# A change to a kernel

A Trainium2 kernel in raw Bass. Each change is traced through the code before it is run; then its result is given, and at the end why.

## The inputs

The reference program's inputs, by name, type and shape:

~~~text
x: float32 [3125, 160]
src: int32 [53125]
dst: int32 [53125]
edge_attr_16: float32 [53125, 16]
edge_attr_3: float32 [53125, 3]
edge_attr_4: float32 [53125, 4]
edge_attr_64: float32 [53125, 64]
edge_attr_8: float32 [53125, 8]
node_vec1: float32 [3125, 1]
L0_gnn_W_skip0: float32 [64, 96]
L0_gnn_W_skip1: float32 [32, 32]
L0_gnn_W_nl0: float32 [64, 64]
L0_gnn_W_nl1: float32 [32, 32]
L0_gnn_W_fc1: float32 [64, 64]
L0_gnn_W_fc2: float32 [64, 224]
L0_gnn_W_out_s: float32 [96, 96]
L0_gnn_W_out_v: float32 [128, 32]
L1_gnn_W_sc_s: float32 [64, 64]
L1_gnn_W_sc_v: float32 [32, 32]
L1_gnn_W1_s: float32 [64, 64]
L1_gnn_W1_v: float32 [32, 32]
L1_gnn_W2_s: float32 [96, 64]
L1_gnn_W2_v: float32 [96, 32]
L1_gnn_W3: float32 [96, 1]
L1_gnn_fcW1: float32 [8, 64]
L1_gnn_fcW2: float32 [64, 192]
L2_gnn_gamma_s: float32 [64]
L2_gnn_beta_s: float32 [64]
L2_gnn_gamma_v: float32 [32]
L2_gnn_Ws_src: float32 [64, 64]
L2_gnn_Wv_src: float32 [32, 32]
L2_gnn_Ws_dst: float32 [64, 64]
L2_gnn_Wv_dst: float32 [32, 32]
L2_gnn_W_rbf: float32 [16, 224]
L2_gnn_W_alpha: float32 [96, 64]
L2_gnn_alpha_dot: float32 [1, 4, 16]
L2_gnn_Ws_val: float32 [96, 64]
L2_gnn_Wv_val: float32 [128, 32]
L2_gnn_Wg: float32 [64, 32]
L2_gnn_w2_ss: float32 [64]
L2_gnn_w2_sv: float32 [64]
L2_gnn_w2_vs: float32 [32]
L2_gnn_w2_vv0: float32 [32]
L2_gnn_w2_vv1: float32 [32]
L2_gnn_Ws_vlin: float32 [96, 64]
L2_gnn_Wv_vlin: float32 [128, 32]
L2_gnn_Wps: float32 [64, 64]
L2_gnn_Wpv: float32 [32, 32]
L3_gnn_Wfc1: float32 [16, 64]
L3_gnn_Wfc2: float32 [64, 192]
L3_gnn_Wsc0: float32 [64, 64]
L3_gnn_Wsc1: float32 [32, 32]
L3_gnn_Wl1_0: float32 [64, 64]
L3_gnn_Wl1_1: float32 [32, 32]
L3_gnn_Wl2_s: float32 [96, 64]
L3_gnn_Wl2_v: float32 [96, 32]
L3_gnn_Wa: float32 [96, 1]
~~~

## The kernel

This version passes the check below. Parts that the changes do not touch are left out, as marked.

~~~python
from contextlib import ExitStack, contextmanager
import numpy as np
import concourse.bass as bass
from concourse import mybir
F32 = mybir.dt.float32
BF16 = mybir.dt.bfloat16
I32 = mybir.dt.int32
ALU = mybir.AluOpType
ACT = mybir.ActivationFunctionType
AX = mybir.AxisListType
P = 128
N, E = 3125, 53125
CS, CV = 64, 32
D = CS + 3 * CV
NT = -(-N // P)
# ... lines 16 to 19 left out
OCT = 8
TURNS = CHUNKS // OCT
HI = NT + 1
G = 4
SLOT = P * G
SLOTS = (E + NT * (SLOT - 1)) // SLOT
# ... lines 26 to 28 left out
WS, WD = 2 + 3 + 64, 2 + 4 + 8 + 16
PAIRS = SLOTS // 2
# ... lines 31 to 35 left out
class Steps:
    def __init__(self, eng, sem, before=0, per_turn=0, turn=0):
        self.eng, self.sem, self.n, self.per_turn = eng, sem, 0, per_turn
        self.base = turn * per_turn + before
    def did(self, ins):
        ins.then_inc(self.sem, 1)
        self.n += 1
        return self.n
    def wait(self, n):
        self.eng.wait_ge(self.sem, self.base + n)
    def then(self, ins):
        self.wait(self.did(ins))
    def end(self):
        assert not self.per_turn or self.n == self.per_turn, (self.n, self.per_turn)
def settle(eng, passed):
    eng.sem_inc(passed, 1)
# ... lines 52 to 60 left out
def spread(ap, axis, count):
    a = ap.unsqueeze(axis)
    shape = list(a.shape)
    shape[axis] = count
    return a.broadcast_to(shape)
def prepare(nc, d, s):
    with signals(nc) as signal, ExitStack() as ctx:
        def sb(name, shape, dt=F32):
            return ctx.enter_context(nc.sbuf_tensor(name, shape, dt))
# ... lines 70 to 94 left out
                    sp.dma_start(view[a], fill[:, 0:per * w]).then_inc(sem["stored"], 16)
# ... lines 96 to 98 left out
                sp.dma_start(d.keyrow[k].rearrange("(r x) -> r x", x=512), krow[k][:, :]).then_inc(sem["stored"], 16)
                sp.dma_start(d.hirow[k].rearrange("(r x) -> r x", x=512), hrow[k][:, :]).then_inc(sem["stored"], 16)
                stores += 2
            sp.wait_ge(sem["stored"], 16 * stores)
# ... lines 103 to 143 left out
def count_nodes(nc, s):
    with signals(nc) as signal, ExitStack() as ctx:
        def sb(name, shape, dt=F32):
            return ctx.enter_context(nc.sbuf_tensor(name, shape, dt))
# ... lines 148 to 154 left out
        first = [sb(f"tile_first{k}", [HI, 1]) for k in range(2)]
# ... lines 156 to 163 left out
        last = [sb(f"last{k}", [P, SLOTS]) for k in range(2)]
# ... lines 165 to 169 left out
        turned = s.bank[5]
# ... lines 171 to 257 left out
def place_edges(nc, d, s):
    widths = (WS, WD)
    with signals(nc) as signal, ExitStack() as ctx:
        def sb(name, shape, dt=F32):
            return ctx.enter_context(nc.sbuf_tensor(name, shape, dt))
        krow = [sb(f"krow{k}", [P, OCT * P]) for k in range(2)]
        hrow = [sb(f"hrow{k}", [HI, OCT * P]) for k in range(2)]
        pay = [sb(f"place_pay{k}", [P, OCT, widths[k]]) for k in range(2)]
# ... lines 266 to 279 left out
        passed = signal("place_passed")
        count = [s.bank[0][0:HI, 0:P], s.bank[1][0:HI, 0:P]]
# ... lines 282 to 296 left out
                                 ).then_inc(sem["pay_in", k], 16)
# ... lines 298 to 308 left out
        def _(pe):
            for k in range(2):
                pe.matmul(count[k], s.ident[0:HI, 0:HI], s.start[k][:, :], start=True, stop=False,
                          skip_group_check=True).then_inc(sem["count_added", k], 1)
            with pe.Fori(0, TURNS) as t:
                for c in range(OCT):
                    for k in range(2):
# ... lines 316 to 323 left out
                        pe.matmul(count[k], hot_hi[k][:, c, :], hot_lo[k][:, c, :], start=False, stop=False,
                                  skip_group_check=True).then_inc(sem["count_added", k], 1)
# ... lines 326 to 357 left out
                    dve.wait_ge(sem["pay_in", k], (t + 1) * 16)
# ... lines 359 to 375 left out
def outer_steps(dve, st, out, xs, xv, y, y0, w, tmp, cross, fresh):
    per = 128 if cross else 96
    comp = [out[:, :, 96 + per * i:96 + per * (i + 1)] for i in range(3)]
    vec = out[:, :, 96:96 + 3 * per].rearrange("p g (i c) -> p g i c", i=3)
    spread_y = lambda lo, hi, n: spread(y[:, :, lo:hi], 3, n)
    dots = tmp.dots
    st.did(dve.tensor_tensor(dots, xv[:, :, 0:3], spread_y(0, 3, CV), ALU.mult))
    if cross:
        st.did(dve.tensor_tensor(tmp.left, xv[:, :, 1:4], spread_y(2, 5, CV), ALU.mult))
        st.did(dve.tensor_tensor(tmp.right, xv[:, :, 2:5], spread_y(1, 4, CV), ALU.mult))
    if y0 is not None:
        xs0 = tmp.xs0 if w is not None else out[:, :, 0:CS]
        xv0 = tmp.xv0 if w is not None else vec[:, :, :, CS:CS + CV]
        st.did(dve.tensor_tensor(xs0, xs, spread(y0, 2, CS), ALU.mult))
        a = st.did(dve.tensor_tensor(xv0, xv[:, :, 0:3], spread(spread(y0, 2, 3), 3, CV), ALU.mult))
    else:
        xs0, xv0 = xs, xv[:, :, 0:3]
    st.wait(st.n)
    st.did(dve.tensor_tensor(tmp.sum2, dots[:, :, 0], dots[:, :, 1], ALU.add))
    if cross:
        target = tmp.left if w is not None else vec[:, :, :, 96:128]
        st.did(dve.tensor_tensor(target, tmp.left, tmp.right, ALU.subtract))
    st.wait(st.n)
    st.did(dve.tensor_tensor(tmp.dot if w is not None else out[:, :, CS:CS + CV], tmp.sum2, dots[:, :, 2], ALU.add))
    if w is None:
        st.did(dve.tensor_tensor(vec[:, :, :, 0:CS], spread(xs, 2, 3), spread_y(0, 3, CS), ALU.mult))
        st.wait(st.n)
        return
    fresh()
    st.did(dve.tensor_tensor(tmp.ws, w[:, :, CS:2 * CS], xs, ALU.mult))
    st.did(dve.tensor_tensor(out[:, :, 0:CS], w[:, :, 0:CS], xs0, ALU.mult))
    st.did(dve.tensor_tensor(vec[:, :, :, CS:CS + CV], spread(w[:, :, 128:160], 2, 3), xv0, ALU.mult))
    if cross:
        st.did(dve.tensor_tensor(vec[:, :, :, 96:128], spread(w[:, :, 192:224], 2, 3), tmp.left, ALU.mult))
    st.wait(st.n)
    st.did(dve.tensor_tensor(out[:, :, CS:CS + CV], w[:, :, 160:192], tmp.dot, ALU.mult))
    st.did(dve.tensor_tensor(vec[:, :, :, 0:CS], spread(tmp.ws, 2, 3), spread_y(0, 3, CS), ALU.mult))
# ... lines 413 to 418 left out
def edge_layer(nc, s, name, k, rows, table, agg, attr, y_at, y0_at, unit, cross, w1, w2, silu_scale):
# ... lines 420 to 423 left out
    at, kk = attr
    with signals(nc) as signal, ExitStack() as ctx:
        def sb(n, shape, dt=F32):
            return ctx.enter_context(nc.sbuf_tensor(f"{name}_{n}", shape, dt))
        def sem2(n):
            return [signal(f"{name}_{n}{b}") for b in range(2)]
        pay = [sb(f"pay{b}", [P, G, w_row]) for b in range(2)]
        nodes = [sb(f"nodes{b}", [P, G, width]) for b in range(2)]
        index = [sb(f"index{b}", [P, G], I32) for b in range(2)]
        out_row = [sb(f"out_row{b}", [P, 1], I32) for b in range(2)]
        rel = [sb(f"rel{b}", [P, G]) for b in range(2)]
        y5 = [sb(f"y5{b}", [P, G, 5]) for b in range(2)]
        y0 = [sb(f"y0{b}", [P, G]) for b in range(2)]
# ... lines 437 to 444 left out
        at_in = sb("attr_t", [kk, SLOT])
# ... lines 446 to 448 left out
        pay_in, turned, at_copied, hid_made, bent_made, hid_copied, w_made = (sem2(n) for n in (
            "pay_in", "turned", "attr_copied", "hid_made", "bent_made", "hid_copied", "w_made"))
        index_steps, gathered, squared, rooted, product_steps, summed, acc_made, stored, row_copied = (
            sem2(n) for n in ("index_steps", "gathered", "squared", "rooted", "product_steps", "summed", "acc_made",
                              "stored", "row_copied"))
# ... lines 454 to 456 left out
        passed = signal(f"{name}_passed")
        w_ps = [s.pair[b][:, :].rearrange("p (g c) -> p g c", g=G) for b in range(2)]
        turn_ps, hid_ps = s.bank[4], s.bank[5]
# ... lines 460 to 499 left out
        def _(act):
            def front(b, t):
                if unit:
                    act.wait_ge(squared[b], t + 1)
                    act.activation(norm[b][:, :], norm2[b][:, :], ACT.Sqrt).then_inc(rooted[b], 1)
                act.wait_ge(turned[b], t + 1)
                act.activation(at_in[:, :], turn_ps[0:kk, :], ACT.Copy).then_inc(at_copied[b], 1)
                act.wait_ge(hid_made[b], t + 1)
                if silu_scale is None:
                    act.activation(hid[:, :], hid_ps[0:CS, :], ACT.Relu).then_inc(hid_copied[b], 1)
                else:
                    act.wait_ge(hid_copied[1 - b], t + b)
                    act.activation(bent[:, :], hid_ps[0:CS, :], ACT.Tanh, scale=silu_scale / 2).then_inc(bent_made[b], 1)
# ... lines 513 to 518 left out
        def _(pe):
            def front(b, t):
                pe.wait_ge(pay_in[b], 16 * (t + 1))
                pe.wait_ge(at_copied[1 - b], t + b)
                settle(pe, passed)
                for g in range(G):
                    mm = pe.transpose(turn_ps[0:kk, g * P:(g + 1) * P], pay[b][:, g, at:at + kk], s.ident[:, :])
                mm.then_inc(turned[b], 1)
                pe.wait_ge(at_copied[b], t + 1)
                pe.wait_ge(hid_copied[1 - b], t + b)
                settle(pe, passed)
                pe.matmul(hid_ps[0:CS, :], w1, at_in[:, :], start=True, stop=True).then_inc(hid_made[b], 1)
                pe.wait_ge(hid_copied[b], t + 1)
                pe.wait_ge(product_steps[b], PRODUCT_STEPS * t)
                for g in range(G):
                    mm = pe.matmul(w_ps[b][:, g, 0:nw], hid[:, g * P:(g + 1) * P], w2, start=True, stop=True,
                                   skip_group_check=True)
                mm.then_inc(w_made[b], 1)
            def back(b, t):
                pe.wait_ge(product_steps[b], PRODUCT_STEPS * (t + 1))
                pe.wait_ge(acc_made[b], t)
                for g in range(G):
                    mm = pe.matmul(sum_ps[b], hot[b][:, g, :], msg[b][:, g, :], start=(g == 0), stop=(g == G - 1))
                mm.then_inc(summed[b], 1)
# ... lines 543 to 552 left out
        def _(dve):
            def indices(b, t):
                cols = bass.ds(2 * t + b, 1)
                dve.wait_ge(pay_in[b], 16 * (t + 1))
                dve.wait_ge(gathered[b], 16 * G * t)
                dve.wait_ge(product_steps[b], PRODUCT_STEPS * t)
                st = Steps(dve, index_steps[b], 0, INDEX_STEPS, t)
                st.did(dve.tensor_scalar(index[b][:, :], pay[b][:, :, 1], float(N - 1), None, ALU.min))
                st.did(dve.tensor_scalar(rel[b][:, :], pay[b][:, :, 0], s.tile_key[k][:, cols], None, ALU.subtract))
                st.did(dve.tensor_copy(y5[b][:, :, 0:3], pay[b][:, :, y_at:y_at + 3]))
                st.did(dve.tensor_copy(y5[b][:, :, 3:5], pay[b][:, :, y_at:y_at + 2]))
                if y0_at is not None:
                    st.did(dve.tensor_copy(y0[b][:, :], pay[b][:, :, y0_at]))
                if unit:
                    st.did(dve.tensor_tensor(sq[b][:, :, :], pay[b][:, :, y_at:y_at + 3], pay[b][:, :, y_at:y_at + 3],
                                             ALU.mult))
                    st.wait(st.n)
                    dve.tensor_reduce(norm2[b][:, :], sq[b][:, :, :], AX.X, ALU.add).then_inc(squared[b], 1)
                st.end()
            def product(b, t):
                st = Steps(dve, product_steps[b], 0, PRODUCT_STEPS, t)
                dve.wait_ge(index_steps[b], INDEX_STEPS * (t + 1))
                dve.wait_ge(product_steps[1 - b], PRODUCT_STEPS * (t + b))
                dve.wait_ge(summed[b], t)
                st.did(dve.tensor_tensor(hot[b][:, :, :], spread(s.lane[:, :], 1, G), spread(rel[b][:, :], 2, P),
                                         ALU.is_equal))
                y = y5[b]
                if unit:
                    dve.wait_ge(rooted[b], t + 1)
                    st.then(dve.reciprocal(inv[:, :], norm[b][:, :]))
                    st.then(dve.tensor_tensor(yn[:, :, :], y5[b][:, :, :], spread(inv[:, :], 2, 5), ALU.mult))
                    y = yn
                dve.wait_ge(gathered[b], 16 * G * (t + 1))
                outer_steps(dve, st, msg[b][:, :, :], nodes[b][:, :, 0:CS],
                            nodes[b][:, :, CS:width].rearrange("p g (i c) -> p g i c", c=CV), y[:, :, :],
                            y0[b][:, :] if y0_at is not None else None, w_ps[b], tmp, cross,
                            lambda: dve.wait_ge(w_made[b], t + 1))
                st.end()
# ... lines 591 to 625 left out
def node_stage(nc, d, s, wt, layer):
    fw = {0: 480, 1: 384, 2: 164, 3: 384}.get(layer, 0)
    vw = 128 if layer == 0 else 96
    with signals(nc) as signal, ExitStack() as ctx:
        def sb(n, shape, dt=F32):
            return ctx.enter_context(nc.sbuf_tensor(f"node{layer}_{n}", shape, dt))
# ... lines 632 to 637 left out
        sig = sb("sig", [P, 96])
# ... lines 639 to 653 left out
        passed = signal(f"node{layer}_passed")
        ev = {n: signal(f"node{layer}_{n}") for n in names}
        turn_ps, x_ps, z_ps = s.bank[0], s.bank[1], s.bank[2]
# ... lines 657 to 665 left out
        def _(sp):
            with sp.Fori(0, NT) as t:
                at = sp.snap(t * P)
# ... lines 669 to 677 left out
        def _(pool):
            with pool.Fori(0, NT) as t:
                at = pool.snap(t * P)
# ... lines 681 to 694 left out
        def _(pe):
            with pe.Fori(0, NT) as t:
                if layer in (0, 1, 3):
# ... lines 698 to 700 left out
                    for i in range(3):
                        mm = pe.transpose(turn_ps[0:vw, P * (i + 1):P * (i + 2)], agg[:, 96 + vw * i:96 + vw * (i + 1)],
# ... lines 703 to 709 left out
                if layer == 0:
# ... lines 711 to 713 left out
                    for i in range(3):
                        mm = pe.matmul(conv_ps[:, 96 + CV * i:96 + CV * (i + 1)], agg_t[:, P * (i + 1):P * (i + 2)],
                                       wt["out0_v"], start=False, stop=(i == 2), skip_group_check=True)
                    mm.then_inc(ev["mixed"], 1)
                if layer in (1, 3):
# ... lines 719 to 725 left out
                    pe.matmul(conv_ps[:, D:D + 1], agg_t[0:96, 0:P], out_s[:, CS:CS + 1], start=True, stop=True,
                              skip_group_check=True).then_inc(ev["mixed"], 1)
                if layer == 2:
# ... lines 729 to 735 left out
                    pe.matmul(conv_ps[:, CS:D], agg_t[0:96, P:2 * P], wt["two_out_v"], start=True, stop=True,
                              skip_group_check=True).then_inc(ev["mixed"], 1)
                if layer < 3:
# ... lines 739 to 744 left out
                    pe.transpose(z_ps[0:96, P:2 * P], z_from[:, CS:D], s.ident[:, :]).then_inc(ev["z_turned"], 1)
# ... lines 746 to 748 left out
                    for n, (ws, wv) in enumerate(wt["tables"][layer + 1]):
                        pe.matmul(table_ps[:, D * n:D * n + CS], z_t[0:CS, 0:P], ws, start=True, stop=True,
                                  skip_group_check=True)
                        mm = pe.matmul(table_ps[:, D * n + CS:D * (n + 1)], z_t[:, P:2 * P], wv, start=True, stop=True,
                                       skip_group_check=True)
                    mm.then_inc(ev["tabled"], 1)
        @block.scalar
        def _(act):
            with act.Fori(0, NT) as t:
                if layer in (0, 1, 3):
                    act.wait_ge(ev["agg_turned"], t + 1)
                    act.activation(agg_t[0:96, 0:P], turn_ps[0:96, 0:P], ACT.Copy).then_inc(ev["agg_copied"], 1)
                    act.activation(agg_t[0:vw, P:], turn_ps[0:vw, P:], ACT.Copy).then_inc(ev["agg_copied"], 1)
                    act.wait_ge(ev["x_turned"], t + 1)
                    act.activation(x_t[0:CS, 0:P], x_ps[0:CS, 0:P], ACT.Copy).then_inc(ev["x_copied"], 1)
                    act.activation(x_t[:, P:], x_ps[0:96, P:2 * P], ACT.Copy).then_inc(ev["x_copied"], 1)
                if layer == 0:
                    act.wait_ge(ev["mixed"], t + 1)
                    act.activation(sig[:, :], conv_ps[:, 0:96], ACT.Sigmoid).then_inc(ev["sig_made"], 1)
                if layer == 1:
                    act.wait_ge(ev["sines"], 2 * (t + 1))
                    act.activation(small[:, 10:12], small[:, 8:10], ACT.Sin).then_inc(ev["sig_made"], 1)
                if layer == 2:
                    act.wait_ge(ev["agg_turned"], t + 1)
                    act.activation(agg_t[0:CS, 0:P], turn_ps[0:CS, 0:P], ACT.Copy).then_inc(ev["agg_copied"], 1)
                    act.activation(agg_t[0:96, P:2 * P], turn_ps[0:96, P:2 * P], ACT.Copy).then_inc(ev["agg_copied"], 1)
# ... lines 775 to 780 left out
                if layer < 3:
                    act.wait_ge(ev["z_turned"], t + 1)
                    act.activation(z_t[0:CS, 0:P], z_ps[0:CS, 0:P], ACT.Copy).then_inc(ev["z_copied"], 1)
                    act.activation(z_t[:, P:], z_ps[0:96, P:2 * P], ACT.Copy).then_inc(ev["z_copied"], 1)
        @block.vector
        def _(dve):
            with dve.Fori(0, NT) as t:
# ... lines 788 to 791 left out
                if layer == 0:
                    dve.wait_ge(ev["sig_made"], t + 1)
# ... lines 794 to 799 left out
                if layer in (1, 3):
                    dve.wait_ge(ev["mixed"], t + 1)
                if layer == 1:
# ... lines 803 to 810 left out
                    dve.tensor_scalar(scalar(8), scalar(2), -1.0, np.pi / 2, ALU.mult, ALU.add).then_inc(ev["sines"], 1)
                    dve.tensor_scalar(scalar(9), scalar(5), 3.1415925, -3.1415925, ALU.min, ALU.max
                                      ).then_inc(ev["sines"], 1)
                    dve.wait_ge(ev["sig_made"], t + 1)
# ... lines 815 to 828 left out
                if layer == 2:
# ... lines 830 to 832 left out
                    heads = agg[:, 0:160].rearrange("p (h c) -> p h c", h=4)
# ... lines 834 to 836 left out
                    dve.tensor_tensor(gated[:, CS:D].rearrange("p (h c) -> p h c", h=4), heads[:, :, 16:40],
                                      spread(small[:, 4:8], 2, 24), ALU.mult).then_inc(ev["sines"], 1)
                    dve.wait_ge(ev["mixed"], t + 1)
# ... lines 840 to 852 left out
                if layer == 1:
# ... lines 854 to 862 left out
                    dve.tensor_scalar(scalar(7), scalar(0), 1.0 / CV, EPS, ALU.mult, ALU.add).then_inc(ev["varied2"], 1)
# ... lines 864 to 868 left out
                    dve.tensor_tensor(z[:, 0:CS], gated[:, 0:CS], wt["beta_s"], ALU.add).then_inc(ev["z_made"], 1)
# ... lines 870 to 874 left out
                for n in range(len(tables)):
# ... lines 876 to 878 left out
                    else:
                        st.did(dve.tensor_copy(out[n][:, 0:D], src))
                        dve.tensor_copy(out[n][:, D:WRAP], src[:, CS:CS + 2 * CV]).then_inc(ev["tables_made"], 1)
                if st.n:
                    st.wait(st.n)
                st.end()
ROUND = 1.5 * 2.0 ** 23
TURN = []
_left = 2 * np.pi
for _bits in (8, 8):
    _scale = 2.0 ** (_bits - 1 - np.floor(np.log2(_left)))
    TURN.append(float(np.floor(_left * _scale) / _scale))
    _left -= TURN[-1]
TURN.append(float(_left))
NODE_STEPS = {-1: 1, 0: 6, 1: 24, 2: 7, 3: 11}
def attention_edges(nc, d, s, wt):
    k = 1
    with signals(nc) as signal, ExitStack() as ctx:
        def sb(n, shape, dt=F32):
            return ctx.enter_context(nc.sbuf_tensor(f"att_{n}", shape, dt))
        def sem(n):
            return signal(f"att_{n}")
        pay = [sb(f"pay{b}", [P, G, WD]) for b in range(2)]
        here = [sb(f"here{b}", [P, G, WRAP]) for b in range(2)]
        there = [sb(f"there{b}", [P, G, WRAP]) for b in range(2)]
        index = [sb(f"index{b}", [P, 2, G], I32) for b in range(2)]
# ... lines 905 to 934 stand in the diff
        block = ctx.enter_context(nc.Block())
        @block.sync
        def _(sp):
            def load(b, t):
# ... lines 939 to 945 stand in the diff
                to_value = values[bass.ds(j, 1)].rearrange("a p f -> (a p) f")
                to_logit = logits[bass.ds(j, 1)].rearrange("a p f -> (a p) f")
                sp.wait_ge(logit_steps[b], LOGIT * (t + 1))
                sp.dma_start(to_logit, logit[b][:, :, :].rearrange("p g w -> p (g w)")).then_inc(stored[b], 16)
                sp.wait_ge(value_made[b], t + 1)
                sp.dma_start(to_value, value[b][:, :, :].rearrange("p g w -> p (g w)")).then_inc(stored[b], 16)
            load(0, 0)
# ... lines 953 to 956 left out
                load(1, t + 1)
                store(1, t)
            store(0, PAIRS - 1)
            store(1, PAIRS - 1)
            for b in range(2):
                sp.wait_ge(stored[b], 32 * PAIRS)
# ... lines 963 to 969 stand in the diff
                    for g in range(G):
                        pool.indirect_dma_start(out=rows[:, g, :], out_offset=None, in_=table,
                                                in_offset=bass.IndirectOffsetOnAxis(ap=index[b][:, e, g:g + 1], axis=0)
                                                ).then_inc(gathered[b], 16)
            with pool.Fori(0, PAIRS) as t:
                gather(0, t)
# ... lines 976 to 1023 stand in the diff
                            pe.wait_ge(copied[b], 2 * G * t + 2 * (g - 1))
                        pe.transpose(m_ps[g % 2][0:96, 0:P], m[:, g, 0:96], s.ident[:, :])
                        for i in range(3):
                            mm = pe.transpose(m_ps[g % 2][:, P * (i + 1):P * (i + 2)], m[:, g, 96 + P * i:96 + P * (i + 1)],
# ... lines 1028 to 1093 stand in the diff
                dve.wait_ge(logit_steps[1 - b], LOGIT * (t + b))
# ... lines 1095 to 1129 stand in the diff
    with signals(nc) as signal, ExitStack() as ctx:
        def sb(n, shape, dt=F32):
            return ctx.enter_context(nc.sbuf_tensor(f"max_{n}", shape, dt))
        ak = sb("rows", [P, run, 5])
        new_key = sb("new_key", [P, run + 1])
        fwd = [sb(f"fwd{h}", [P, run]) for h in range(4)]
        bwd = [sb(f"bwd{h}", [P, run]) for h in range(4)]
# ... lines 1137 to 1139 left out
        row = {n: sb(f"row_{n}", [4, P]) for n in ("first", "last", "head", "tail", "single", "from_left", "from_right",
# ... lines 1141 to 1143 left out
        sem = {n: signal(f"max_{n}") for n in ("rows_in", "steps", "rows_made", "cols_made", "stored",
# ... lines 1145 to 1147 left out
        def _(sp):
            sp.dma_start(ak[:, :, :], d.logit.rearrange("(p r) w -> p r w", p=P)).then_inc(sem["rows_in"], 16)
            sp.wait_ge(sem["steps"], STEPS)
            sp.dma_start(d.best.rearrange("(p r) w -> p r w", p=P), best[:, :, :]).then_inc(sem["stored"], 16)
            sp.wait_ge(sem["stored"], 16)
        @block.tensor
        def _(pe):
            pe.wait_ge(sem["ends_made"], 2)
            for n in range(4):
                mm = pe.matmul(s.bank[n][0:4, 0:P], ends[:, n, :], s.ident[:, :], start=True, stop=True)
            mm.then_inc(sem["rows_made"], 1)
            pe.wait_ge(sem["moved_made"], 4)
            for n, (name, at) in enumerate((("key_left", 0), ("key_right", 1), ("in_left", 0), ("in_right", 1))):
                mm = pe.matmul(s.bank[4 + n][:, 0:4], moved[name][:, at:at + P], s.ident[0:4, 0:4], start=True, stop=True)
            mm.then_inc(sem["cols_made"], 1)
        @block.vector
        def _(dve):
            st = Steps(dve, sem["steps"])
# ... lines 1166 to 1206 left out
            for name, at, src in (("key_left", 1, "last"), ("key_right", 0, "first"), ("in_left", 1, "run_f"),
                                  ("in_right", 0, "run_b")):
                dve.tensor_copy(moved[name][:, at:at + P], row[src][:, :]).then_inc(sem["moved_made"], 1)
# ... lines 1210 to 1223 left out
def attention_sums(nc, d, s):
    k = 1
    with signals(nc) as signal, ExitStack() as ctx:
        def sb(n, shape, dt=F32):
            return ctx.enter_context(nc.sbuf_tensor(f"sum_{n}", shape, dt))
        def pair(n):
            return [signal(f"sum_{n}{b}") for b in range(2)]
        fw = D + 4
        value = [sb(f"value{b}", [P, G, D]) for b in range(2)]
        logit = [sb(f"logit{b}", [P, G, 5]) for b in range(2)]
# ... lines 1234 to 1240 left out
        loaded, lead_steps, exped, msg_steps, summed, acc_made, stored, row_copied = (pair(n) for n in (
            "loaded", "lead_steps", "exped", "msg_steps", "summed", "acc_made", "stored", "row_copied"))
        zeroed = signal("sum_zeroed")
        passed = signal("sum_passed")
# ... lines 1245 to 1260 left out
        def _(pool):
            with pool.Fori(0, PAIRS) as t:
                for b in range(2):
                    pool.wait_ge(acc_made[b], t + 1)
                    settle(pool, passed)
                    pool.indirect_dma_start(out=d.agg[2], out_offset=bass.IndirectOffsetOnAxis(ap=out_row[b][:, 0:1], axis=0),
                                            in_=acc[b][:, :], in_offset=None, bounds_check=NPAD - 1, oob_is_err=False
                                            ).then_inc(stored[b], 16)
            for b in range(2):
                pool.wait_ge(stored[b], 16 * PAIRS)
# ... lines 1271 to 1278 left out
        def _(pe):
            with pe.Fori(0, PAIRS) as t:
                for b in range(2):
                    pe.wait_ge(msg_steps[b], MSG * (t + 1))
                    pe.wait_ge(acc_made[b], t)
                    for g in range(G):
                        mm = pe.matmul(sum_ps[b], hot[b][:, g, :], msg[b][:, g, :], start=(g == 0), stop=(g == G - 1))
                    mm.then_inc(summed[b], 1)
        @block.vector
        def _(dve):
# ... lines 1289 to 1299 left out
            def weigh(b, t):
# ... lines 1301 to 1303 left out
                heads = G * 4
# ... lines 1305 to 1308 left out
            def carry(b, t):
                col = bass.ds(2 * t + b, 1)
                dve.wait_ge(summed[b], t + 1)
                dve.wait_ge(stored[b], 16 * t)
# ... lines 1313 to 1333 left out
def memory(nc, ctx):
    def sb(name, shape, dt=F32):
        return ctx.enter_context(nc.sbuf_tensor(name, shape, dt))
    s = Parts()
    s.ident, s.before, s.after, s.lane, s.ones = (sb(n, [P, P]) for n in ("ident", "before", "after", "lane_f", "ones"))
# ... lines 1339 to 1343 left out
    s.out_row = [sb(f"out_row{k}", [P, SLOTS], I32) for k in range(2)]
    s.degree = sb("degree", [P, HI])
    s.attr = sb("node_attr", [P, NT])
    s.pair = [ctx.enter_context(nc.psum_tensor(f"pair{i}", [P, 1024], F32)) for i in range(4)]
    s.bank = [s.pair[i // 2][:, i % 2 * 512:i % 2 * 512 + 512] for i in range(8)]
    return s
WEIGHTS = {
# ... lines 1351 to 1357 stand in the diff
    "hid0": (64, 64), "paths0": (64, 224), "hid1": (8, 64), "paths1": (64, 192), "hid3": (16, 64), "paths3": (64, 192),
    "val_t": (64, 96), "gate": (64, 32), "depth_s": (96, 1), "depth_v": (128, 1),
    "gamma_s": (128, 64), "beta_s": (128, 64), "gamma_v": (128, 96), "alpha_dot": (128, 64),
}
def weights(nc, ctx, d, s):
    w = {n: ctx.enter_context(nc.sbuf_tensor(f"w_{n}", list(shape), F32)) for n, shape in WEIGHTS.items()}
    conv = 1.0 / (8 * 96 ** 0.5)
# ... lines 1365 to 1374 left out
    scaled += [("first_v", 96, 128, 0, 32, 1 / ROOT2), ("depth_s", 64, 96, 0, 1, 1 / ROOT3),
               ("depth_v", 96, 128, 0, 1, 1 / ROOT2)]
    with signals(nc) as signal, ExitStack() as inner:
        loaded, steps, gated = (signal(f"weights_{n}") for n in ("loaded", "steps", "gated"))
# ... lines 1379 to 1393 left out
        def _(pe):
            pe.wait_ge(loaded, 16 * (len(WEIGHTS) + 1))
            pe.matmul(s.bank[0][0:96, 0:32], w["val_t"][:, :], w["gate"][:, :], start=True, stop=True).then_inc(gated, 1)
# ... lines 1397 to 1403 left out
            st.did(dve.tensor_copy(w["first_s"][:, 128:160], s.bank[0][0:96, 0:32]))
            st.wait(st.n)
            st.did(dve.tensor_scalar(w["first_s"][64:96, :], w["first_s"][64:96, :], 1 / ROOT3, None, ALU.mult))
            st.did(dve.tensor_scalar(w["second_s"][:, :], w["second_s"][:, :], w["depth_s"][:, 0:1], None, ALU.mult))
            st.did(dve.tensor_scalar(w["second_v"][:, :], w["second_v"][:, :], w["depth_v"][:, 0:1], None, ALU.mult))
            st.wait(st.n)
    wt = {n: t[:, :] for n, t in w.items()}
    wt["tables"] = [[(wt[f"tab{n}_s"], wt[f"tab{n}_v"]) for n in names] for names in (["0"], ["1"], ["2a", "2b"], ["3"])]
    return wt
def program(nc, d):
    with ExitStack() as ctx:
        s = memory(nc, ctx)
        prepare(nc, d, s)
        wt = weights(nc, ctx, d, s)
# ... lines 1418 to 1433 left out
def tensors(nc, dram):
# ... lines 1435 to 1437 left out
    d.attrs = [dram(f"attrs{k}", [CHUNKS, P, (WS, WD)[k] - 2], F32, "ExternalInput") for k in range(2)]
# ... lines 1439 to 1441 left out
    d.weights = {n: dram(f"weight_{n}", [m] if n in row else [k, 128 if n == "first_s" else m], F32, "ExternalInput")
# ... lines 1443 to 1445 left out
    d.sorted_d = dram("sorted_d", [ROWS, WD], F32, "Internal")
# ... lines 1447 to 1452 left out
    d.value = dram("value", [ROWS, D], F32, "Internal")
    d.logit = dram("logit", [ROWS, 5], F32, "Internal")
    d.best = dram("best", [ROWS, 4], F32, "Internal")
    return d
def component_major(a):
    v = a[:, CS:].reshape(-1, CV, 3).transpose(0, 2, 1).reshape(-1, 3 * CV)
    return np.concatenate([a[:, :CS], v], axis=1)
def blocks(w):
    out = np.zeros((3 * CV, 3 * CV), w.dtype)
# ... lines 1462 to 1467 stand in the diff
        out[:, i, :, i, :] = w.reshape(4, 8, CV)
    return out.reshape(96, 96)
def laid_out(a):
    a = {n: np.asarray(v) for n, v in a.items()}
    def rows(x, n, fill):
        return np.concatenate([x, np.full((n - x.shape[0],) + x.shape[1:], fill, x.dtype)])
    m = {}
    for k, name in enumerate(("src", "dst")):
        key = rows(a[name], EPAD, NPAD)
        m[f"key_cols{k}"] = np.ascontiguousarray(key.reshape(CHUNKS, P).T)
        m[f"key_rows{k}"] = key.reshape(-1, 512)
    for k, names in enumerate((("edge_attr_3", "edge_attr_64"), ("edge_attr_4", "edge_attr_8", "edge_attr_16"))):
        m[f"attrs{k}"] = rows(np.concatenate([a[n] for n in names], axis=1), EPAD, 1).reshape(CHUNKS, P, -1)
    m["node_vec"] = np.ascontiguousarray(rows(a["node_vec1"], NPAD, 1).reshape(NT, P).T)
    m["x_rows"] = rows(component_major(a["x"]), NPAD, 0)
    g = lambda n: a[n]
    w = {
        "skip0_s": g("L0_gnn_W_skip0"), "skip0_v": blocks(g("L0_gnn_W_skip1")), "out0_s": g("L0_gnn_W_out_s"),
        "out0_v": g("L0_gnn_W_out_v"),
        "skip1_s": g("L1_gnn_W_sc_s"), "skip1_v": blocks(g("L1_gnn_W_sc_v")),
# ... lines 1488 to 1494 stand in the diff
        "tab1_s": g("L1_gnn_W1_s"), "tab1_v": blocks(g("L1_gnn_W1_v")),
        "tab2a_s": g("L2_gnn_Ws_src"), "tab2a_v": blocks(g("L2_gnn_Wv_src")),
        "tab2b_s": g("L2_gnn_Ws_dst"), "tab2b_v": blocks(g("L2_gnn_Wv_dst")),
        "tab3_s": g("L3_gnn_Wl1_0"), "tab3_v": blocks(g("L3_gnn_Wl1_1")),
        "hid0": g("L0_gnn_W_fc1"), "paths0": g("L0_gnn_W_fc2"), "hid1": g("L1_gnn_fcW1"), "paths1": g("L1_gnn_fcW2"),
        "hid3": g("L3_gnn_Wfc1"), "paths3": g("L3_gnn_Wfc2"),
        "val_t": np.ascontiguousarray(g("L2_gnn_Ws_val").T), "gate": g("L2_gnn_Wg"),
        "depth_s": np.concatenate([g("L2_gnn_w2_ss"), g("L2_gnn_w2_vv0")])[:, None],
        "depth_v": np.concatenate([g("L2_gnn_w2_sv"), g("L2_gnn_w2_vs"), g("L2_gnn_w2_vv1")])[:, None],
        "gamma_s": g("L2_gnn_gamma_s"), "beta_s": g("L2_gnn_beta_s"),
        "gamma_v": np.concatenate([g("L2_gnn_gamma_v")] * 3), "alpha_dot": g("L2_gnn_alpha_dot").reshape(-1),
    }
    m.update({f"weight_{n}": np.ascontiguousarray(v) for n, v in w.items()})
    return m
def kernel(**inputs):
# ... lines 1510 to 1512 left out
    d = tensors(nc, lambda name, shape, dt, kind: nc.dram_tensor(name, list(shape), dt, kind=kind).ap())
    program(nc, d)
    r = run_bass_kernel_spmd(nc, [laid_out(inputs)], core_ids=[0])
    x = r.results[0]["new_x"][:N]
    v = x[:, CS:].reshape(N, 3, CV).transpose(0, 2, 1).reshape(N, 3 * CV)
    return np.concatenate([x[:, :CS], v], axis=1)
~~~

## The check

Each version is built for the chip and then run in the instruction-level simulator with its race detector on. The run must end, and the outputs must be finite and agree with the reference within bounds. A version can fail by a data race, a semaphore race, a deadlock, NaN or inf, wrong values, a read of memory that it has not written, or a refusal by the build. The simulator fills memory that was never written with NaN and refuses most reads of bytes that still belong to an earlier tile.

## Change 1, to the kernel above

~~~diff
--- before.py
+++ after.py
@@ -905,30 +905,33 @@
         own = [sb(f"own{b}", [P, G]) for b in range(2)]
         y5 = [sb(f"y5{b}", [P, G, 5]) for b in range(2)]
         y0 = [sb(f"y0{b}", [P, G]) for b in range(2)]
+        keys = [sb(f"keys{b}", [P, G]) for b in range(2)]
         logit = [sb(f"logit{b}", [P, G, 5]) for b in range(2)]
         value = [sb(f"value{b}", [P, G, D]) for b in range(2)]
         feat = sb("feat", [P, G, WRAP])
-        m = sb("m", [P, G, 480])
+        m1 = [sb(f"m1{b}", [P, G, 480]) for b in range(2)]
+        m2 = [sb(f"m2{b}", [P, G, 480]) for b in range(2)]
         m_t = [sb(f"m_t{h}", [P, 512]) for h in range(2)]
-        at_in = sb("attr_t", [16, SLOT])
-        sig = sb("sig", [P, G, 96])
+        at_in = sb("pay_t", [G * WD, P])
+        sig = [sb(f"sig{b}", [P, G, 96]) for b in range(2)]
         lin = sb("lin", [P, G, CS])
         lrelu = sb("lrelu", [P, G, CS])
         dotted = sb("dotted", [P, G, CS])
         vv = sb("vv", [P, G, 5, CV])
         tmp = product_scratch(sb, "att")
         pair = lambda n: [sem(f"{n}{b}") for b in range(2)]
-        pay_in, index_steps, gathered, product_steps, stored, value_made, logit_steps = (pair(n) for n in (
-            "pay_in", "index_steps", "gathered", "product_steps", "stored", "value_made", "logit_steps"))
-        turned, at_copied, w_made, m_turned, m_copied, mixed, sig_made, gate_steps, m2_steps, m2_turned, m2_copied, mixed2 = (
-            pair(n) for n in ("turned", "attr_copied", "w_made", "m_turned", "m_copied", "mixed", "sig_made",
-                              "gate_steps", "m2_steps", "m2_turned", "m2_copied", "mixed2"))
+        (pay_in, address_steps, vector_steps, gathered, product_steps, stored, value_made, logit_steps, turned,
+         at_copied, w_made, m_turned, m_copied, mixed, sig_made, gate_steps, m2_steps, m2_turned, m2_copied, mixed2) = (
+            pair(n) for n in ("pay_in", "address_steps", "vector_steps", "gathered", "product_steps", "stored",
+                              "value_made", "logit_steps", "turned", "attr_copied", "w_made", "m_turned", "m_copied",
+                              "mixed", "sig_made", "gate_steps", "m2_steps", "m2_turned", "m2_copied", "mixed2"))
         passed = sem("passed")
         w_ps = s.pair[0][:, :].rearrange("p (g c) -> p g c", g=G)
-        turn_ps = s.bank[2]
         m_ps = [s.bank[4], s.bank[5]]
         mix_ps = s.pair[3][:, :].rearrange("p (g c) -> p g c", g=G)
-        INDEX, PRODUCT, GATE, M2, LOGIT = 7, 15, 2, 9, 4
+        mix2_ps = [s.bank[2 + g // 3][:, D * (g % 3):D * (g % 3 + 1)] for g in range(G)]
+        turn_ps = s.bank[3][0:G * WD, 256:256 + P]
+        ADDRESS, VECTOR, PRODUCT, GATE, M2, LOGIT = 3, 4, 15, 2, 9, 5
         loads = d.sorted_d.rearrange("(j p g) w -> j p (g w)", p=P, g=G)
         values = d.value.rearrange("(j p g) w -> j p (g w)", p=P, g=G)
         logits = d.logit.rearrange("(j p g) w -> j p (g w)", p=P, g=G)
@@ -939,7 +942,9 @@
                 src = loads[bass.ds(sp.snap(2 * t + b), 1)].rearrange("a p f -> (a p) f")
                 sp.wait_ge(turned[b], t)
                 settle(sp, passed)
-                sp.wait_ge(index_steps[b], INDEX * t)
+                sp.wait_ge(address_steps[b], ADDRESS * t)
+                settle(sp, passed)
+                sp.wait_ge(vector_steps[b], VECTOR * t)
                 sp.dma_start(pay[b][:, :, :].rearrange("p g w -> p (g w)"), src).then_inc(pay_in[b], 16)
             def store(b, t):
                 j = sp.snap(2 * t + b)
@@ -963,7 +968,7 @@
         @block.gpsimd
         def _(pool):
             def gather(b, t):
-                pool.wait_ge(index_steps[b], INDEX * (t + 1))
+                pool.wait_ge(address_steps[b], ADDRESS * (t + 1))
                 pool.wait_ge(product_steps[b], PRODUCT * t)
                 settle(pool, passed)
                 for e, (rows, table) in enumerate(((there[b], d.table2s), (here[b], d.table2d))):
@@ -976,48 +981,60 @@
                 gather(1, t)
         @block.scalar
         def _(act):
-            def front(b, t):
+            def copy_attr(b, t):
                 act.wait_ge(turned[b], t + 1)
-                act.activation(at_in[:, :], turn_ps[0:16, :], ACT.Copy).then_inc(at_copied[b], 1)
+                act.activation(at_in[:, :], turn_ps, ACT.Copy).then_inc(at_copied[b], 1)
             def copy_m(b, t, signal, signals):
                 for g in range(G):
                     act.wait_ge(signal[b], G * t + g + 1)
                     act.activation(m_t[g % 2][0:96, 0:P], m_ps[g % 2][0:96, 0:P], ACT.Copy).then_inc(signals[b], 1)
                     act.activation(m_t[g % 2][:, P:], m_ps[g % 2][:, P:], ACT.Copy).then_inc(signals[b], 1)
-            def back(b, t):
-                copy_m(b, t, m_turned, m_copied)
+            def gates(b, t):
                 act.wait_ge(mixed[b], t + 1)
-                act.wait_ge(m2_steps[1 - b], M2 * (t + b))
-                act.activation(sig[:, :, :], mix_ps[:, :, CS:CS + 96], ACT.Sigmoid).then_inc(sig_made[b], 1)
-                copy_m(b, t, m2_turned, m2_copied)
+                act.wait_ge(m2_steps[b], M2 * t)
+                act.activation(sig[b][:, :, :], mix_ps[:, :, CS:CS + 96], ACT.Sigmoid).then_inc(sig_made[b], 1)
+            def copy_value(b, t):
                 act.wait_ge(mixed2[b], t + 1)
                 act.wait_ge(stored[b], 32 * t)
-                act.activation(value[b][:, :, :], mix_ps[:, :, 0:D], ACT.Copy).then_inc(value_made[b], 1)
-            front(0, 0)
+                act.activation(value[b][:, 0:3, :], s.bank[2][:, 0:3 * D].rearrange("p (g c) -> p g c", g=3), ACT.Copy)
+                act.activation(value[b][:, 3, :], mix2_ps[3], ACT.Copy).then_inc(value_made[b], 1)
+            copy_attr(0, 0)
+            copy_m(0, 0, m_turned, m_copied)
+            copy_attr(1, 0)
+            gates(0, 0)
             with act.Fori(0, PAIRS - 1) as t:
-                front(1, t)
-                back(0, t)
-                front(0, t + 1)
-                back(1, t)
-            front(1, PAIRS - 1)
-            back(0, PAIRS - 1)
-            back(1, PAIRS - 1)
+                copy_m(1, t, m_turned, m_copied)
+                copy_attr(0, t + 1)
+                gates(1, t)
+                copy_m(0, t, m2_turned, m2_copied)
+                copy_value(0, t)
+                copy_m(0, t + 1, m_turned, m_copied)
+                copy_attr(1, t + 1)
+                gates(0, t + 1)
+                copy_m(1, t, m2_turned, m2_copied)
+                copy_value(1, t)
+            copy_m(1, PAIRS - 1, m_turned, m_copied)
+            gates(1, PAIRS - 1)
+            for b in range(2):
+                copy_m(b, PAIRS - 1, m2_turned, m2_copied)
+                copy_value(b, PAIRS - 1)
         @block.tensor
         def _(pe):
             def front(b, t):
                 pe.wait_ge(pay_in[b], 16 * (t + 1))
                 pe.wait_ge(at_copied[1 - b], t + b)
-                for g in range(G):
-                    mm = pe.transpose(turn_ps[0:16, g * P:(g + 1) * P], pay[b][:, g, 14:30], s.ident[:, :])
-                mm.then_inc(turned[b], 1)
+                if not isinstance(t, int):
+                    pe.wait_ge(value_made[1 - b], t - 1 + b)
+                settle(pe, passed)
+                pe.transpose(turn_ps, pay[b][:, :, :].rearrange("p g w -> p (g w)"), s.ident[:, :]).then_inc(turned[b], 1)
                 pe.wait_ge(at_copied[b], t + 1)
                 pe.wait_ge(product_steps[1 - b], PRODUCT * (t + b))
+                settle(pe, passed)
                 for g in range(G):
-                    mm = pe.matmul(w_ps[:, g, 0:224], at_in[:, g * P:(g + 1) * P], wt["rbf"], start=True, stop=True,
-                                   skip_group_check=True)
+                    mm = pe.matmul(w_ps[:, g, 0:224], at_in[:, :], wt["rbf"][:, 224 * g:224 * (g + 1)], start=True,
+                                   stop=True, skip_group_check=True)
                 mm.then_inc(w_made[b], 1)
-            def turn_and_mix(b, t, ready, count, signal, copied, done, mix):
-                pe.wait_ge(ready[b], count * (t + 1))
+            def turn_and_mix(b, t, m, signal, copied, mix, free):
                 for g in range(G + 1):
                     if g < G:
                         if g >= 2:
@@ -1028,66 +1045,83 @@
                                               s.ident[:, :])
                         mm.then_inc(signal[b], 1)
                     if g > 0:
+                        if g == 1:
+                            free()
                         pe.wait_ge(copied[b], 2 * G * t + 2 * g)
                         mm = mix(g - 1, m_t[(g - 1) % 2])
-                mm.then_inc(done[b], 1)
+                return mm
             def first_mix(g, mt):
                 mm = pe.matmul(mix_ps[:, g, 0:D], mt[0:96, 0:P], wt["first_s"], start=True, stop=True, skip_group_check=True)
                 for i in range(3):
-                    mm = pe.matmul(mix_ps[:, g, D + CV * i:D + CV * (i + 1)], mt[:, P * (i + 1):P * (i + 2)], wt["first_v"],
-                                   start=True, stop=True, skip_group_check=True)
+                    mm = pe.matmul(mix_ps[:, g, D + CV * i:D + CV * (i + 1)], mt[:, P * (i + 1):P * (i + 2)],
+                                   wt["first_v"], start=True, stop=True, skip_group_check=True)
                 return mm
             def second_mix(g, mt):
-                heads = mix_ps[:, g, 0:D].rearrange("p (h c) -> p h c", h=4)
+                heads = mix2_ps[g].rearrange("p (h c) -> p h c", h=4)
                 mm = pe.matmul(heads[:, :, 0:16], mt[0:96, 0:P], wt["second_s"], start=True, stop=True, skip_group_check=True)
                 for i in range(3):
                     mm = pe.matmul(heads[:, :, 16 + 8 * i:24 + 8 * i], mt[:, P * (i + 1):P * (i + 2)], wt["second_v"],
                                    start=True, stop=True, skip_group_check=True)
                 return mm
-            def back(b, t):
-                pe.wait_ge(value_made[1 - b], t + b)
-                turn_and_mix(b, t, product_steps, PRODUCT, m_turned, m_copied, mixed, first_mix)
-                pe.wait_ge(logit_steps[b], LOGIT * t + 1)
-                pe.wait_ge(gate_steps[b], GATE * (t + 1))
-                turn_and_mix(b, t, m2_steps, M2, m2_turned, m2_copied, mixed2, second_mix)
+            def first(b, t):
+                def free():
+                    if b or not isinstance(t, int):
+                        pe.wait_ge(logit_steps[1 - b], LOGIT * (t + b - 1) + 1)
+                        pe.wait_ge(gate_steps[1 - b], GATE * (t + b))
+                pe.wait_ge(product_steps[b], PRODUCT * (t + 1))
+                turn_and_mix(b, t, m1[b], m_turned, m_copied, first_mix, free).then_inc(mixed[b], 1)
+            def second(b, t):
+                pe.wait_ge(m2_steps[b], M2 * (t + 1))
+                turn_and_mix(b, t, m2[b], m2_turned, m2_copied, second_mix,
+                             lambda: pe.wait_ge(value_made[1 - b], t + b)).then_inc(mixed2[b], 1)
             front(0, 0)
+            first(0, 0)
+            front(1, 0)
             with pe.Fori(0, PAIRS - 1) as t:
-                front(1, t)
-                back(0, t)
+                first(1, t)
                 front(0, t + 1)
-                back(1, t)
-            front(1, PAIRS - 1)
-            back(0, PAIRS - 1)
-            back(1, PAIRS - 1)
+                second(0, t)
+                first(0, t + 1)
+                front(1, t + 1)
+                second(1, t)
+            first(1, PAIRS - 1)
+            second(0, PAIRS - 1)
+            second(1, PAIRS - 1)
         @block.vector
         def _(dve):
-            def indices(b, t):
+            def addresses(b, t):
                 dve.wait_ge(pay_in[b], 16 * (t + 1))
                 dve.wait_ge(gathered[b], 2 * 16 * G * t)
+                dve.wait_ge(product_steps[b], PRODUCT * t)
+                st = Steps(dve, address_steps[b], 0, ADDRESS, t)
+                st.did(dve.tensor_scalar(index[b][:, 0, :], pay[b][:, :, 1], float(N - 1), None, ALU.min))
+                st.then(dve.tensor_scalar(own[b][:, :], pay[b][:, :, 0], 2.0, 0.0, ALU.subtract, ALU.max))
+                st.did(dve.tensor_scalar(index[b][:, 1, :], own[b][:, :], float(N - 1), None, ALU.min))
+                st.end()
+            def vectors(b, t):
                 dve.wait_ge(m2_steps[b], M2 * t)
-                st = Steps(dve, index_steps[b], 0, INDEX, t)
-                st.did(dve.tensor_scalar(index[b][:, 0, :], pay[b][:, :, 1], float(N - 1), None, ALU.min))
-                st.did(dve.tensor_scalar(own[b][:, :], pay[b][:, :, 0], 2.0, 0.0, ALU.subtract, ALU.max))
-                dve.wait_ge(stored[b], 32 * t)
-                st.did(dve.tensor_copy(logit[b][:, :, 4], pay[b][:, :, 0]))
+                dve.wait_ge(logit_steps[b], LOGIT * t)
+                st = Steps(dve, vector_steps[b], 0, VECTOR, t)
+                st.did(dve.tensor_copy(keys[b][:, :], pay[b][:, :, 0]))
                 st.did(dve.tensor_copy(y5[b][:, :, 0:3], pay[b][:, :, 3:6]))
                 st.did(dve.tensor_copy(y5[b][:, :, 3:5], pay[b][:, :, 3:5]))
                 st.did(dve.tensor_copy(y0[b][:, :], pay[b][:, :, 2]))
-                st.wait(2)
-                st.did(dve.tensor_scalar(index[b][:, 1, :], own[b][:, :], float(N - 1), None, ALU.min))
+                st.wait(st.n)
                 st.end()
             def product(b, t):
+                vectors(b, t)
                 st = Steps(dve, product_steps[b], 0, PRODUCT, t)
-                dve.wait_ge(index_steps[b], INDEX * (t + 1))
                 dve.wait_ge(gathered[b], 2 * 16 * G * (t + 1))
-                dve.wait_ge(m2_turned[1 - b], G * (t + b))
-                dve.wait_ge(m2_steps[1 - b], M2 * (t + b))
+                dve.wait_ge(m_turned[b], G * t)
+                if b or not isinstance(t, int):
+                    dve.wait_ge(product_steps[1 - b], PRODUCT * (t + b))
+                    dve.wait_ge(m2_steps[b], M2 * t)
                 st.then(dve.tensor_tensor(feat[:, :, :], here[b][:, :, :], there[b][:, :, :], ALU.add))
-                outer_steps(dve, st, m[:, :, :], feat[:, :, 0:CS],
+                outer_steps(dve, st, m1[b][:, :, :], feat[:, :, 0:CS],
                             feat[:, :, CS:].rearrange("p g (i c) -> p g i c", c=CV), y5[b][:, :, :], y0[b][:, :],
                             w_ps, tmp, True, lambda: dve.wait_ge(w_made[b], t + 1))
                 st.end()
-            def finish(b, t):
+            def finish(b, t, last=False):
                 lg = Steps(dve, logit_steps[b], 0, LOGIT, t)
                 gt = Steps(dve, gate_steps[b], 0, GATE, t)
                 dve.wait_ge(mixed[b], t + 1)
@@ -1095,35 +1129,40 @@
                 dve.wait_ge(sig_made[b], t + 1)
                 lg.did(dve.tensor_copy(lin[:, :, :], mix_ps[:, :, 0:CS]))
                 gt.did(dve.tensor_tensor(vv[:, :, 0:3, :], mix_ps[:, :, D:D + 96].rearrange("p g (i c) -> p g i c", i=3),
-                                         spread(sig[:, :, CS:96], 2, 3), ALU.mult))
+                                         spread(sig[b][:, :, CS:96], 2, 3), ALU.mult))
                 gt.wait(gt.n)
                 gt.did(dve.tensor_copy(vv[:, :, 3:5, :], vv[:, :, 0:2, :]))
                 gt.wait(gt.n)
                 st = Steps(dve, m2_steps[b], 0, M2, t)
-                dve.wait_ge(m_turned[b], G * (t + 1))
-                dve.wait_ge(product_steps[b], PRODUCT * (t + 1))
-                outer_steps(dve, st, m[:, :, :], sig[:, :, 0:CS], vv[:, :, :, :], y5[b][:, :, :], y0[b][:, :],
+                dve.wait_ge(m2_turned[b], G * t)
+                if not last:
+                    dve.wait_ge(product_steps[1 - b], PRODUCT * (t + b + 1))
+                else:
+                    dve.wait_ge(m2_steps[1 - b], M2 * (t + 1))
+                outer_steps(dve, st, m2[b][:, :, :], sig[b][:, :, 0:CS], vv[:, :, :, :], y5[b][:, :, :], y0[b][:, :],
                             None, tmp, True, None)
                 st.end()
                 lg.wait(lg.n)
                 lg.then(dve.scalar_tensor_tensor(lrelu[:, :, :], lin[:, :, :], 0.2, lin[:, :, :], ALU.mult, ALU.max))
                 lg.then(dve.tensor_tensor(dotted[:, :, :], lrelu[:, :, :], spread(wt["alpha_dot"], 1, G), ALU.mult))
+                dve.wait_ge(stored[b], 32 * t)
+                lg.did(dve.tensor_copy(logit[b][:, :, 4], keys[b][:, :]))
                 lg.then(dve.tensor_reduce(logit[b][:, :, 0:4], dotted[:, :, :].rearrange("p g (h c) -> p g h c", h=4),
                                           AX.X, ALU.add))
                 lg.end()
-            indices(0, 0)
+            addresses(0, 0)
+            addresses(1, 0)
+            product(0, 0)
             with dve.Fori(0, PAIRS - 1) as t:
-                indices(1, t)
-                product(0, t)
+                product(1, t)
+                addresses(0, t + 1)
                 finish(0, t)
-                indices(0, t + 1)
-                product(1, t)
+                product(0, t + 1)
+                addresses(1, t + 1)
                 finish(1, t)
-            indices(1, PAIRS - 1)
-            product(0, PAIRS - 1)
+            product(1, PAIRS - 1)
             finish(0, PAIRS - 1)
-            product(1, PAIRS - 1)
-            finish(1, PAIRS - 1)
+            finish(1, PAIRS - 1, last=True)
 BIG = 1e38
 def segment_max(nc, d, s):
     run = ROWS // P
@@ -1351,7 +1390,7 @@
     "skip0_s": (64, 96), "skip0_v": (96, 96), "out0_s": (96, 96), "out0_v": (128, 32),
     "skip1_s": (64, 64), "skip1_v": (96, 96), "out1_s": (96, 65), "out1_v": (96, 32),
     "skip3_s": (64, 64), "skip3_v": (96, 96), "out3_s": (96, 65), "out3_v": (96, 32),
-    "rbf": (16, 224), "first_s": (96, 160), "first_v": (128, 32), "second_s": (96, 64), "second_v": (128, 32),
+    "rbf": (G * WD, G * 224), "first_s": (96, 160), "first_v": (128, 32), "second_s": (96, 64), "second_v": (128, 32),
     "two_out_s": (64, 64), "two_out_v": (96, 96),
     "tab0_s": (64, 64), "tab0_v": (96, 96), "tab1_s": (64, 64), "tab1_v": (96, 96), "tab2a_s": (64, 64),
     "tab2a_v": (96, 96), "tab2b_s": (64, 64), "tab2b_v": (96, 96), "tab3_s": (64, 64), "tab3_v": (96, 96),
@@ -1462,6 +1501,12 @@
     for i in range(3):
         out[CV * i:CV * (i + 1), CV * i:CV * (i + 1)] = w
     return out
+def of_row(w, at):
+    k, m = w.shape
+    out = np.zeros((G, WD, G, m), w.dtype)
+    for g in range(G):
+        out[g, at:at + k, g] = w
+    return out.reshape(G * WD, G * m)
 def head_blocks(w):
     out = np.zeros((4, 3, 8, 3, CV), w.dtype)
     for i in range(3):
@@ -1488,7 +1533,7 @@
         "out1_s": np.concatenate([g("L1_gnn_W2_s"), g("L1_gnn_W3")], axis=1), "out1_v": g("L1_gnn_W2_v"),
         "skip3_s": g("L3_gnn_Wsc0"), "skip3_v": blocks(g("L3_gnn_Wsc1")),
         "out3_s": np.concatenate([g("L3_gnn_Wl2_s"), g("L3_gnn_Wa")], axis=1), "out3_v": g("L3_gnn_Wl2_v"),
-        "rbf": g("L2_gnn_W_rbf"), "first_s": np.concatenate([g("L2_gnn_W_alpha"), g("L2_gnn_Ws_val")], axis=1),
+        "rbf": of_row(g("L2_gnn_W_rbf"), 14), "first_s": np.concatenate([g("L2_gnn_W_alpha"), g("L2_gnn_Ws_val")], axis=1),
         "first_v": g("L2_gnn_Wv_val"), "second_s": g("L2_gnn_Ws_vlin"), "second_v": g("L2_gnn_Wv_vlin"),
         "two_out_s": g("L2_gnn_Wps"), "two_out_v": head_blocks(g("L2_gnn_Wpv")),
         "tab0_s": g("L0_gnn_W_nl0"), "tab0_v": blocks(g("L0_gnn_W_nl1")),
~~~

### Trace

1. Hunks in diff order.
- Allocations: `keys`; `m` becomes `m1[b]` and `m2[b]`; `sig` is doubled; `at_in` becomes [120, 128].
- Semaphores: `index_steps` splits into `address_steps` (3) and `vector_steps` (4). LOGIT goes from 4 to 5.
- PSUM: `mix2_ps` takes bank 2 columns 0:480 and bank 3 columns 0:160. `turn_ps` takes bank 3 columns 256:384 on 120 partitions.
- SP and Pool: `load` and `gather` wait on the new names.
- ACT, PE and DVE: bodies are split and the pair order is skewed.
- Weights: `rbf` becomes (120, 896) through `of_row`.

2. PSUM extents.
- G*WD = 4*30 = 120. Bank 3 spans 512 columns, so 0:160 and 256:384 are disjoint.
- Bank 2 holds 3*160 = 480. `w_ps` is banks 0-1, `m_ps` 4-5, `mix_ps` 6-7 (160+96 = 256 per g).
- The transpose takes [128, 120] to [120, 128]. The matmul contracts K=120 from `at_in` [120, 128] against `wt["rbf"][:, 224g:...]`. No output exceeds a bank.

3. Does bank 3 collide, since PE writes `turn_ps` there while ACT reads `mix2_ps[3]`? The Trainium skill's PSUM page says two engines on one bank and quadrant collide even at disjoint columns.
- `front(0, t+1)` waits `value_made[1]` >= t. The last second mix on PE was `second(1, t-1)`, whose copy gives t.
- `front(1, t+1)` waits `value_made[0]` >= t+1, and the previous mix was `second(0, t)`.
- In the prologue no second mix has happened, so the int skip is harmless.
- In reverse, `front` waits `at_copied[b]` >= t+1 before PE goes on, so ACT's read of `turn_ps` is finished.

4. Can `second` overwrite a value still being read? Its `free` waits `value_made[1-b]` >= t+b: for b=0 that is `second(1, t-1)`, for b=1 `second(0, t)`. Both are the immediate predecessors.
- `copy_value` issues two activations, and only the second increments. Both the store and PE rely on the first having completed. The PSUM page calls the ScalarE queue strict FIFO, and an engine-attached update fires on completion. The instructions run one behind another on one pipeline, so a later ACTIVATE finishing first is not expected. Some risk stays, because every other printed activation has its own increment.

5. `mix_ps`, banks 6-7.
- `first(1, t)` waits `logit_steps[0]` >= 5t+1 and `gate_steps[0]` >= 2(t+1), the reads of `finish(0, t)`.
- `first(0, t+1)` waits `logit_steps[1]` >= 5t+1 and `gate_steps[1]` >= 2(t+1).
- `finish` reads only after `sig_made`, so ACT and DVE do not meet in the banks.
- The skip in `first(0, 0)` has no earlier reader.

6. `m_ps` and `m_t`. Each `turn_and_mix` ends after waiting 2*G*t+8 copies, so the next call's transposes 0 and 1 find banks 4-5 read. Transpose g (g >= 2) waits 2(g-1) copies. ACT rewrites `m_t[g % 2]` after transpose g, which PE issues after mix g-2. The PSUM page states matmuls complete in program order.

7. DVE scratch. The order is product(1,t), finish(0,t), product(0,t+1), finish(1,t).
- `tmp`: finish(0,t) waits `product_steps[1]` >= 15(t+1); finish(1,t) waits `product_steps[0]` >= 15(t+2).
- product(0,t+1) waits `m2_steps[0]` >= 9(t+1); product(1,t) waits `m2_steps[1]` >= 9t.
- Last trip: `last=True` waits `m2_steps[0]` >= 9*PAIRS. Without that branch the wait would ask for 15(PAIRS+1) and hang, so the branch matters.
- `feat`: `product_steps[1-b]` >= 15(t+b) covers the other product.
- `vv`: `outer_steps` with w None returns after `st.wait(st.n)`; `sig[b]`: ACT's `gates` waits `m2_steps[b]` >= 9t before it rewrites it.
- `m1[b]` is guarded by `m_turned[b]` >= 4t, `m2[b]` by `m2_turned[b]` >= 4t.

8. Split indices. `vectors` has no `pay_in` wait. `addresses(b, t)` always precedes it on DVE with `pay_in[b]` >= 16(t+1).
- `pay` reuse: `load` waits `turned`, `address_steps` 3t and `vector_steps` 4t, all three readers.
- `y5`/`y0` reuse waits `m2_steps[b]` >= 9t; `keys` waits `logit_steps[b]` >= 5t.
- `own` is read after `st.then`. Its rewrite follows `pay_in`, whose load waited 3t.
- `index` reuse waits `gathered`. `here` and `there` keep the `product_steps` wait.

9. Counts.
- Addresses 3, vectors 4.
- Product 1 + 14 = 15 from printed steps.
- M2: 3 + 2 + 2 + 1 + 1 = 9.
- Logit: `lin`, `lrelu`, `dotted`, key copy, reduce = 5. The reduce waits 5 before the store can matter, and `stored[b]` >= 32t stands before both logit writes.

10. Deadlock, prologue.
- DVE's `addresses(1, 0)` before `product(0, 0)` needs load(1, 0). Lines 953 to 956 are left out; `load(1, t + 1)` inside the loop makes a load(1, 0) necessary somewhere, but its place is unseen.
- PE: front(0,0) gives `w_made[0]`=1, product(0,0) reaches 15, first(0,0) runs with ACT `copy_m(0,0)`, and front(1,0) pairs with `copy_attr(1,0)`.
- `gates(0,0)` follows `mixed[0]`=1.

11. Deadlock, middle trip.
- PE in first(1,t) stops for finish(0,t). DVE before that needs addresses(0,t+1), hence a load needing `turned[0]` t+1, already given.
- ACT did `gates(0,t)` before `copy_m(1,t)`, so DVE is released.
- PE front(0,t+1), ACT `copy_attr(0,t+1)` and DVE product(0,t+1) agree.
- second(0,t) uses m2 from finish(0,t), and ACT's `gates(1,t)` precedes its copies with `mixed[1]` already given.
- load(1,t+1) may sit behind store(0,t), which needs `value_made[0]` t+1; second(0,t) does not depend on it.
- finish(1,t) then frees first(0,t+1).
- Epilogue: first(1), second(0), second(1) match ACT and DVE. No cycle appears.

12. Values. `of_row(w, 14)` places w at rows 30g+14..30g+29 and column block g. The transposed row is 30g+w, matching `(g w)`. The other rows multiply by zero, so non-finite payload would give NaN. The record has exactly 2+4+8+16 = 30 columns, all carrying keys or attributes, and filler comes from `fill`; its value is left out. A partial scaling of `rbf` by rows in lines 1365 to 1374 would break this, but those lines are left out. The printed scalings fold into `first_*` and `depth_*`.

13. Space. `m` grows by 23,040 bytes per partition, `sig` by 1,536, `rbf` by 2,688, `keys` by 32, and `at_in` falls by 1,536. The stage holds roughly 80 KB plus some 17 KB of weights, far from the limit. Semaphores grow by two.

14. Weighing. No printed line yields a fault. The riskiest new access is the shared bank 3, closed by `pe.wait_ge(value_made[1 - b], t - 1 + b)` and the `at_copied[b]` wait. The remaining doubt is the unsignalled first activation in `copy_value` and the hidden scaling list. The forecast is a pass.

Verdict before the run: it passes the check (chance of passing: 81 in 100).

### Result

The version passed the check.

## Why change 1 passed

A near version deadlocked:

~~~text
DeadlockException: Deadlock detected!
simulate(): machine quiescent with 10 timeline(s) still parked — deadlock:
  Core 0: ACT waits for PE, PE waits for ACT.
  The program has branches, so an instruction said to be still to come may never run.
  Core 0: ACT is stuck at I-2801 (Activation, kernel.py:986): att_turned0 (Sem116) is 1 and must be >= 2. PE I-3058 (Matmult, kernel.py:1029) would add 1, but comes 1 instruction after I-3057, where PE is stuck.
[cut]
~~~

From that version to this one:

~~~diff
--- before.py
+++ after.py
@@ -1025,5 +1025,5 @@
                 pe.wait_ge(at_copied[1 - b], t + b)
                 if not isinstance(t, int):
-                    pe.wait_ge(value_made[b], t)
+                    pe.wait_ge(value_made[1 - b], t - 1 + b)
                 settle(pe, passed)
                 pe.transpose(turn_ps, pay[b][:, :, :].rearrange("p g w -> p (g w)"), s.ident[:, :]).then_inc(turned[b], 1)
~~~

The riskiest place is bank 3. It holds `turn_ps` (columns 256:384) and `mix2_ps[3]` (columns 0:160), so PE must not transpose while ACT's `copy_value` reads it. A skill page gives the rule: two engines on one bank and quadrant collide even at disjoint columns. The line is `pe.wait_ge(value_made[1 - b], t - 1 + b)`.

Its index must also name a second mix that PE has already issued. In the loop, `front(0, t + 1)` waits for `value_made[1]` >= t, from `second(1, t-1)`. `front(1, t + 1)` waits for `value_made[0]` >= t+1, from `second(0, t)`, issued earlier in the trip.

The near version has `pe.wait_ge(value_made[b], t)`. In the first trip `front(0, 1)` then needs `value_made[0]` >= 1, which comes from `copy_value(0, 0)` after `second(0, 0)`. PE issues that mix later. ACT stands at `copy_attr(0, 1)`: the message shows `att_turned0` at 1 and needing 2, with I-3058, the transpose, one instruction after the place where PE is stuck. The message does not name PE's semaphore; by the code it is likely `value_made[0]`.

In reverse, `pe.wait_ge(at_copied[b], t + 1)` ends ACT's read of `turn_ps` before a later second mix writes bank 3.

The trace in hindsight. The forecast was right. Step 3 decided it: it works out both `value_made` targets, t and t+1, and finds each met by the latest second mix already issued. Step 11 adds the order of PE, ACT and DVE.

The recounts hold: 15 product steps, 9 for M2, 5 for LOGIT, +23,040 bytes for `m`, two more semaphores. One clause is short: step 12 says that the printed scalings fold into `first_*` and `depth_*`, but the printed code also scales `second_s` and `second_v` by `depth_s` and `depth_v`. None of the printed scalings touches `rbf`, so the verdict is unchanged. 

Steps 10 and 11 rested on left-out lines for the loads, and step 12 on the unprinted `fill` and scaling list. The passing run settles these for the check. It also settles there the doubt in step 4 about the first, unsignalled activation in `copy_value`; for the chip that stays unproved, not run.

To carry over. When a software-pipelined change puts a transpose target in a bank that another engine reads, check that the new wait covers the latest earlier use of the bank, and that its count in the first loop trip comes from work issued before the wait on that engine.
